# A change to a kernel

A Trainium2 kernel in raw Bass. Each change is traced through the code before it is run; then its result is given, and at the end why.

## The inputs

From the reference program:

~~~python
kernel_name = 'mk_conv_preact_d4_conv_nchw16_832dc0'
~~~

The reference program's inputs, by name, type and shape:

~~~text
x: float32 [8, 16, 512, 512]
L0_conv_w: float32 [16]
L0_conv_b: float32 [1]
L1_conv_w_real: float32 [16, 16, 3, 3]
L1_conv_w_imag: float32 [16, 16, 3, 3]
L1_conv_b_real: float32 [16]
L1_conv_b_imag: float32 [16]
L2_conv_weight_int8: float32 [16, 16, 3, 3]
L2_conv_scale_weight: float32 [16]
L2_conv_bias: float32 [16]
L3_conv_weight: float32 [16, 16, 3, 3]
~~~

## The kernel

This version passes the check below. Parts that the changes do not touch are left out, as marked.

~~~python
import concourse.bass as bass
from concourse import mybir
from contextlib import ExitStack
import numpy as np
C, H, W = 16, 512, 512
BANDS = 8
J = H // BANDS
P = 128
ITEMS = J + 1
HALF = W // 2
NQ = W // 8
NE = HALF // 2 + 1
NO = HALF // 2
GB = 3 * P
GW = 2 * 3 * GB
X_SCALE = 32.0
F_SCALE = 64.0
G_SCALE = 256.0
XH_SCALE = 2.0
Y_SCALE = 0.25
I_SCALE = 2.0 ** 14
EDGE_XH_SCALE = 0.125
EDGE_Y_SCALE = 2.0 ** -8
R_SCALE = 0.125
W_SCALE = 256.0
MAGIC = 1.5 * 2.0 ** 23
def halves(a):
    hi = a.astype(np.float16)
    return hi, (a - hi.astype(np.float64)).astype(np.float16)
def tables():
# ... lines 31 to 42 left out
    def fwd(k, length):
        n = np.arange(length).reshape(-1, P)
        a = 2 * np.pi * ((n[:, :, None] * k) % W) / W
        m = np.concatenate([np.cos(a), -np.sin(a)], -1) * F_SCALE
        m[np.abs(m) < 1e-9] = 0
        return np.stack(halves(m), 2).transpose(1, 0, 2, 3).copy()
# ... lines 49 to 51 left out
    n2 = np.arange(HALF)
    def inv(k):
        a = 2 * np.pi * ((k[:, None] * n2) % W) / W
        w = np.where(k == 0, 1.0, 2.0)[:, None] / W * I_SCALE
        m = np.stack([np.cos(a) * w, -np.sin(a) * w], 1)
        m[np.abs(m) < 1e-9] = 0
        return np.stack(halves(m), 2)
    t["inv_even"] = inv(2 * np.arange(NO))
    t["inv_odd"] = inv(2 * np.arange(NO) + 1)
    nyq = np.zeros((P, HALF), np.float16)
    nyq[P - 1] = (1.0 - 2.0 * (n2 % 2)) * I_SCALE / W
    t["inv_nyq"] = nyq
    full = np.arange(W)
    k = np.arange(NE + NO)
    wk = np.where((k == 0) | (k == HALF), 1.0, 2.0) / W
    a = 2 * np.pi * ((k[:, None] * full) % W) / W
    row0 = (p % BANDS == 0)[:, None]
    t["bias_re"] = (row0 * (wk[:, None] * np.cos(a)).sum(0)).astype(np.float32)
# ... lines 70 to 94 left out
def wait_alone(eng, sem, value, passed):
    eng.wait_ge(sem, value)
    eng.sem_inc(passed, 1)
def program(nc, x, w0, b0, w1r, w1i, b1r, b1i, w2, sw2, b2, w3, out):
    f32, f16 = mybir.dt.float32, mybir.dt.float16
    ALU = mybir.AluOpType
    ACT = mybir.ActivationFunctionType
    AX = mybir.AxisListType.X
    B = x.shape[0]
    consts = {k: nc.inline_tensor(v, name="c_" + k).ap() for k, v in tables().items()}
    gscr = nc.dram_tensor("row_weights", (ITEMS, P, GW), f16, kind="Internal").ap()
    x2s = nc.dram_tensor("after_layer1", (B, H, C, W), f32, kind="Internal").ap()
    ctx = ExitStack()
    with ctx:
        def sb(name, shape, dt=f32, c=ctx):
            return c.enter_context(nc.sbuf_tensor(name, shape, dt))
        def ps(name, shape, c=ctx):
            return c.enter_context(nc.psum_tensor(name, shape, f32))
        def sem(name, c=ctx):
            return c.enter_context(nc.semaphore(name))
        saved = sb("saved", [P, B, 3])
        ident = sb("ident", [P, P])
        chain = sem("dve_chain")
        links = [0]
        passed = sem("passed")
        class Chain:
            def __init__(self, base):
                self.base, self.n = base, 0
            def __call__(self, ins):
                self.n += 1
                ins.then_inc(chain, 1)
                nc.vector.wait_ge(chain, self.base + self.n)
        with ExitStack() as p1:
            X = sb("X", [P, J, 2, HALF], f32, p1)
# ... lines 129 to 135 left out
            bias0 = sb("bias0", [P, 1], f32, p1)
            fwd_even0 = sb("fwd_even0", [P, 1, 2, 2 * (NQ + 1)], f16, p1)
            fwd_even1 = sb("fwd_even1", [P, 1, 2, 2 * NQ], f16, p1)
            fwd_odd = sb("fwd_odd", [P, 2, 2, 2 * NO], f16, p1)
            inv_even = sb("inv_even", [P, 2, 2, HALF], f16, p1)
            inv_odd = sb("inv_odd", [P, 2, 2, HALF], f16, p1)
            inv_nyq = sb("inv_nyq", [P, HALF], f16, p1)
            biasrow = sb("biasrow", [P, W], f32, p1)
            bre = sb("bre", [P, 1], f32, p1)
            bim = sb("bim", [P, 1], f32, p1)
            hi_slot = sb("hi_slot", [P, 1], f32, p1)
            lo_slot = sb("lo_slot", [P, 1], f32, p1)
            plain_slot = sb("plain_slot", [P, 1], f32, p1)
# ... lines 149 to 151 left out
            def image_view(b):
                return x[b].rearrange("c (s j) w -> (c s) j w", s=BANDS)
            with ExitStack() as p0:
# ... lines 155 to 159 left out
                base = sb("base", [P, 3, 3, C], f32, p0)
# ... lines 161 to 176 left out
                edge_ready = sem("edge_ready", p0)
                stored = [sem(f"rows_stored{k}", p0) for k in range(2)]
                edge_stored = sem("edge_stored", p0)
                loads = [(t, consts[n]) for n, t in (
                    ("ident", ident), ("gmean1", gmean1), ("trig", trig), ("bandmask", bandmask),
                    ("chanmask", chanmask), ("fwd_even0", fwd_even0), ("fwd_even1", fwd_even1), ("fwd_odd", fwd_odd), ("inv_even", inv_even),
                    ("inv_odd", inv_odd), ("inv_nyq", inv_nyq), ("hi_slot", hi_slot), ("lo_slot", lo_slot),
                    ("plain_slot", plain_slot), ("edgemask", edgemask), ("bias_re", bias_re), ("bias_im", bias_im))]
                def spread(engine, k, h, t):
                    return engine.tensor_tensor(
                        gbuf[:, k, t, h * 3 * GB:(h + 1) * 3 * GB].rearrange("p (x s) -> p x s", s=BANDS),
                        comph[:, k, h, t].unsqueeze(2).broadcast_to([P, 144, BANDS]),
                        maskh[:, :].unsqueeze(1).broadcast_to([P, 144, BANDS]), ALU.mult)
                def whole(t):
                    return t[tuple(slice(None) for _ in t.shape)]
# ... lines 192 to 215 left out
                    def _(act):
                        act.wait_ge(setup_in, n_setup)
                        for c in range(J // 4):
                            if c:
                                act.wait_ge(loaded, 16 * c)
                            act.dma_start(Xf[:, 4 * c:4 * c + 4], image_view(0)[:, 4 * c:4 * c + 4]).then_inc(loaded, 16)
# ... lines 222 to 240 left out
                        def put(dst, k, src, sign):
                            link(nc.vector.tensor_scalar(dst[:, :, k], src, float(sign), None, ALU.mult))
# ... lines 243 to 289 left out
                    def _(pool):
                        pool.wait_ge(masks_ready, 1)
                        with pool.Fori(0, J // 4) as g:
                            for k in range(2):
                                pool.wait_ge(comp_ready, g * 2 + k + 1)
                                for t in range(2):
                                    m = spread(nc.gpsimd, k, 1, t)
                                m.then_inc(lo_ready, 1)
            with ExitStack() as pm:
# ... lines 299 to 327 left out
                sumw = sb("sumw", [P, 2, C, BANDS], f32, pm)
                xn = sb("xn", [P, 2, W], f32, pm)
                half = sb("half", [P, 2, HALF], f32, pm)
                fold = sb("fold", [P, 2, W], f32, pm)
                xt = sb("xt", [P, 2, 2, W], f16, pm)
                xh = sb("xh", [P, 2, 2, 2 * NE + 2 * (NO + 1)], f16, pm)
                yt = sb("yt", [P, 2, 2, 5 * P], f16, pm)
                gw = sb("gw", [P, 4, GW], f16, pm)
                back = sb("back", [P, 4, P], f16, pm)
                rhi = sb("rhi", [P, W], f16, pm)
                rlo = sb("rlo", [P, W], f16, pm)
                edge_back = sb("edge_back", [P, W], f16, pm)
                pT = ps("pT", [P, W], pm)
                pM = ps("pM", [P, 4, W], pm)
                pF, pY = pM[:, 0:2], pM[:, 2:4]
                pZ = ps("pZ", [P, W], pm)
                pS = ps("pS", [P, W], pm)
                pE = ps("pE", [P, W], pm)
                def s_(n):
                    return sem(n, pm)
                stored = [s_(f"tile_stored{k}") for k in range(4)]
# ... lines 349 to 354 left out
                sumw_ready, sum_done = s_("sumw_ready"), s_("sum_done")
                norm1_ready = s_("norm1_ready")
                xn_ready, half_ready, fold_ready = s_("xn_ready"), s_("half_ready"), s_("fold_ready")
                t_done, xt_hi, xt_lo = s_("t_done"), s_("xt_hi"), s_("xt_lo")
                f_done, xh_hi, xh_lo = s_("f_done"), s_("xh_hi"), s_("xh_lo")
                yt_done, yt_hi, yt_lo = s_("yt_done"), s_("yt_hi"), s_("yt_lo")
                z_done, z_free, edge_hi, edge_ready = s_("z_done"), s_("z_free"), s_("edge_hi"), s_("edge_ready")
                tile_stats = s_("tile_stats")
                pads_ready = s_("pads_ready")
                SMALL = 6
                Z_CREDIT = 4
                AHEAD = J // 4 - 3
                NEXT = 16
                block = pm.enter_context(nc.Block())
                @block.sync
                def _(sp):
                    for k in range(4):
                        sp.sem_inc(stored[k], 16)
                    def row_weights(b, u, k):
                        if isinstance(u, int) and u < 4:
                            sp.wait_ge(z_done, b * ITEMS + Z_CREDIT)
                        else:
                            sp.wait_ge(z_done, b * ITEMS + u - 3 + Z_CREDIT)
                        sp.dma_start(gw[:, k], gscr[u]).then_inc(gw_in[k], 16)
                        sp.dma_start(back[:, k], consts["back"][u]).then_inc(gw_in[k], 16)
                    def store(b, j, k, n):
                        wait_alone(sp, stored[k], (b * (J // 4) + n + 1) * 16, passed)
                        sp.wait_ge(z_free, b * ITEMS + j + 2)
                        sp.dma_start(x2s[b].rearrange("(s j) c w -> j c s w", s=BANDS)[j], Xf[:, j]).then_inc(stored[k], 16)
                    def load(b, c, more):
                        wait_alone(sp, loaded, (b * (J // 4) + c) * 16, passed)
                        wait_alone(sp, tile_stats, (b - 1) * J + c * 4 + 4, passed)
                        if more:
                            sp.dma_start(Xf[:, bass.ds(c * 4, 4)], image_view(b)[:, bass.ds(c * 4, 4)]).then_inc(loaded, 16)
                        else:
                            sp.sem_inc(loaded, 16)
                    def group(b, g, c, weights, more, skip_load=False):
                        for k in range(4):
                            j = g * 16 + 4 * c + k
                            if weights or k == 0:
                                row_weights(b, j + 4, k)
                            store(b, j, k, g * 4 + c)
                        if not skip_load:
                            load(b + 1, g * 4 + c - 1, more)
# ... lines 399 to 416 left out
                def _(pool):
                    nc.gpsimd.memset(sumw[:, :, :, :], 0.0).then_inc(pads_ready, 1)
                    nc.gpsimd.memset(xh[:, :, :, :], 0.0).then_inc(pads_ready, 1)
                    pool.wait_ge(pads_ready, 2)
                    def root(b, n):
                        pool.wait_ge(var_ready, b * 3 + n + 1)
                        nc.gpsimd.tensor_tensor(rstd[:, :], var[:, 1:2], half_pow[:, :], ALU.pow).then_inc(rstd_done, 1)
                    def sum_weights(b, j, k, first):
                        if not first:
                            pool.wait_ge(sum_done, b * J + j - 1)
                        nc.gpsimd.tensor_tensor(sumw[:, k, :, 0:3],
                                                chanmask[:, :].unsqueeze(2).broadcast_to([P, C, 3]),
                                                trig[:, j].unsqueeze(1).broadcast_to([P, C, 3]), ALU.mult).then_inc(sumw_ready, 1)
                    def folded(b, i, k):
                        pool.wait_ge(xn_ready, b * ITEMS + i + 1)
                        nc.gpsimd.tensor_tensor(half[:, k], xn[:, k, 0:HALF], xn[:, k, HALF:W], ALU.add).then_inc(half_ready, 1)
                        nc.gpsimd.tensor_tensor(fold[:, k, HALF:W], xn[:, k, 0:HALF], xn[:, k, HALF:W], ALU.subtract)
                        pool.wait_ge(half_ready, b * ITEMS + i + 1)
                        nc.gpsimd.tensor_tensor(fold[:, k, 0:P], half[:, k, 0:P], half[:, k, P:HALF], ALU.add)
                        nc.gpsimd.tensor_tensor(fold[:, k, P:HALF], half[:, k, 0:P], half[:, k, P:HALF],
                                                ALU.subtract).then_inc(fold_ready, 1)
                    with pool.Fori(0, B) as b:
                        root(b, 0)
# ... lines 440 to 451 left out
                def _(act):
                    def leaky(b, j, k):
                        act.wait_ge(lin_done, b * J + j + 1)
                        nc.scalar.activation(pM[:, k], pM[:, k], ACT.Relu, bias=relu_b[:, :],
                                             scale=relu_s[:, :]).then_inc(leaky_done, 1)
                    def squares(b, j, k):
                        act.wait_ge(x1_done, b * J + j + 1)
                        act.wait_ge(sq_done, b * J + j + 1)
                        nc.scalar.activation(unused[:, (k + 2) % 4], Xf[:, j], ACT.Square, bias=mean_x[:, 1:2],
                                             accum_out=sq1[:, bass.ds(j, 1)]).then_inc(sq_done, 1)
                    def normal(b, u, k):
                        if isinstance(u, int) and u == 0:
                            nc.scalar.activation(xn[:, k], pE[:, :], ACT.Identity, bias=bse[:, :],
                                                 scale=rstd[:, :]).then_inc(xn_ready, 1)
                        else:
                            nc.scalar.activation(xn[:, k], Xf[:, u - 1], ACT.Identity, bias=bs1[:, :],
                                                 scale=rs1[:, :]).then_inc(xn_ready, 1)
                    def step(b, i, k, on):
                        o = (k + 1) % 2
                        if on(0):
                            act.wait_ge(t_done, b * ITEMS + i + 1)
                            nc.scalar.activation(xt[:, k, 0], pT[:, :], ACT.Copy).then_inc(xt_hi, 1)
                        if on(-1):
                            normal(b, i + 1, o)
                        if on(1):
                            act.wait_ge(f_done, b * ITEMS + i)
                            scale = (EDGE_XH_SCALE / F_SCALE if isinstance(i, int) and i == 1
                                     else XH_SCALE / (X_SCALE * F_SCALE))
                            nc.scalar.activation(xh[:, o, 0, 0:2 * NE], pF[:, 0, 0:2 * NE], ACT.Copy, scale=scale)
                            nc.scalar.activation(xh[:, o, 0, 2 * NE:].rearrange("p (t m) -> p t m", t=2)[:, :, 1:],
                                                 pF[:, 1, 0:2 * NO].rearrange("p (t m) -> p t m", t=2), ACT.Copy,
                                                 scale=scale).then_inc(xh_hi, 1)
                        if on(2):
                            act.wait_ge(yt_done, b * ITEMS + i - 1)
                            scale = (EDGE_Y_SCALE / (EDGE_XH_SCALE * G_SCALE) if isinstance(i, int) and i == 2
                                     else Y_SCALE / (XH_SCALE * G_SCALE))
                            nc.scalar.activation(yt[:, k, 0], pY[:, :, :].rearrange("p a w -> p (a w)")[:, 0:5 * P],
                                                 ACT.Copy, scale=scale).then_inc(yt_hi, 1)
                        if isinstance(i, int) and i == 3:
                            act.wait_ge(z_done, b * ITEMS + 1 + Z_CREDIT)
                            nc.scalar.activation(rhi[:, :], pZ[:, :], ACT.Copy,
                                                 scale=R_SCALE / (EDGE_Y_SCALE * I_SCALE)).then_inc(edge_hi, 1)
                    act.wait_ge(pads_ready, 2)
                    act.sem_inc(sq_done, 4)
                    with act.Fori(0, B) as b:
                        act.wait_ge(scale0_ready, b + 1)
# ... lines 498 to 519 left out
                def _(pe):
                    pe.sem_inc(z_done, Z_CREDIT)
                    pe.sem_inc(y_free, 4)
                    def small(b, n, outs, lhsT, rhs):
                        pe.wait_ge(small_in, b * SMALL + n + 1)
                        nc.tensor.matmul(outs, lhsT, rhs, start=True, stop=True).then_inc(small_out, 1)
                    def mix(b, half, j, k):
                        if half == 0:
                            pe.wait_ge(y_free, b * J + j + 1)
                        elif not (isinstance(j, int) and j < 4):
                            pe.wait_ge(x1_done, b * J + j - 3)
                        else:
                            pe.wait_ge(y_free, b * J + J + j + 1)
                        nc.tensor.matmul(pM[:, k], mix0s[:, :], Xf[:, j], start=True, stop=True).then_inc(y_done, 1)
                    def row_sums(b, j, k, first, last):
                        pe.wait_ge(x1_done, b * J + j + 1)
                        pe.wait_ge(sumw_ready, b * J + j + 1)
                        nc.tensor.matmul(pE[:, :], sumw[:, k].rearrange("p c s -> p (c s)"), Xf[:, j],
                                         start=first, stop=last).then_inc(sum_done, 1)
                    def three(dst, left, right, group, first=False, last=False):
                        for n, (p, q) in enumerate(((0, 0), (0, 1), (1, 0))):
                            m = nc.tensor.matmul(dst, left(p), right(q), start=first and n == 0, stop=last and n == 2)
                        return m
                    def step(b, i, k4, on):
# ... lines 544 to 565 left out
                        if on(2):
# ... lines 567 to 585 left out
                                        g0 = d * GB + (P if r == 0 else 0)
                                        m = three(pY[:, 0, col:col + 2 * P],
                                                  lambda h, a=a: xh[:, k, h, a:a + P],
                                                  lambda h, g0=g0: gw[:, s, h * 3 * GB + g0:h * 3 * GB + g0 + 2 * P],
                                                  None, n == 0, n == 5)
                                        n += 1
                            for n, (d, a, g0) in enumerate(((0, odd[0] + 1, P), (0, odd[1] + 1, 0), (1, even[0] + 1, P))):
                                m = three(pY[:, 1, 0:P], lambda h, a=a: xh[:, k, h, a:a + P],
                                          lambda h, g=d * GB + g0: gw[:, s, h * 3 * GB + g:h * 3 * GB + g + P],
                                          None, n == 0, n == 2)
                            m.then_inc(yt_done, 1)
                        if on(3):
                            edge = isinstance(i, int) and i == 3
                            if not on(2):
                                pe.wait_ge(yt_lo, q + i - 2)
                            if not edge:
                                pe.wait_ge(z_free, q + i - 3)
                                s = (k4 + 1) % 4
                                nc.tensor.matmul(pZ[:, :], back[:, s], edge_back[:, :], start=True, stop=False)
                            for c in range(2):
                                three(pZ[:, 0:HALF], lambda h, c=c: yt[:, o, h, c * P:(c + 1) * P],
                                      lambda h, c=c: inv_even[:, c, h], None, edge and c == 0, False)
                            for h in range(2):
                                nc.tensor.matmul(pZ[:, 0:HALF], yt[:, o, h, 4 * P:5 * P], inv_nyq[:, :], start=False, stop=False)
                            for c in range(2):
                                m = three(pZ[:, HALF:W], lambda h, c=c: yt[:, o, h, (c + 2) * P:(c + 3) * P],
                                          lambda h, c=c: inv_odd[:, c, h], None, False, c == 1)
                            m.then_inc(z_done, 1)
                    groups = {}
                    def i_group(i, k4):
                        g = groups["g"]
                        return g if k4 >= 2 else g - 1
# ... lines 618 to 648 left out
                def _(dve):
                    def group_stats(link, b, n, small_n):
                        dve.wait_ge(small_out, b * SMALL + small_n + 1)
                        link(nc.vector.tensor_copy(gm[:, :], pS[:, 0:2]))
                        link(nc.vector.scalar_tensor_tensor(out=var[:, 0:1], in0=gm[:, 0:1], scalar=gm[:, 0:1], in1=gm[:, 1:2],
                                                            op0=ALU.mult, op1=ALU.subtract))
                        nc.vector.tensor_scalar(var[:, 1:2], var[:, 0:1], -1.0, 1e-5, ALU.mult, ALU.add).then_inc(var_ready, 1)
                        dve.wait_ge(rstd_done, b * 3 + n + 1)
                        link(nc.vector.tensor_tensor(rm[:, :], rstd[:, :], gm[:, 0:1], ALU.mult))
                    def extremes(link):
                        link(nc.vector.tensor_reduce(ext[:, 0:1], tmax[:, :], AX, ALU.max))
                        link(nc.vector.tensor_reduce(lk[:, 0:1], tmin[:, :], AX, ALU.min))
                    def x1_linear(b, j, k):
                        dve.wait_ge(y_done, b * 2 * J + J + j + 1)
                        nc.vector.scalar_tensor_tensor(out=Xf[:, j], in0=pM[:, k], scalar=lin0[:, :], in1=Xf[:, j],
                                                       op0=ALU.mult, op1=ALU.add).then_inc(lin_done, 1)
                    def x1_tile(b, j, k):
                        dve.wait_ge(leaky_done, b * J + j + 1)
                        nc.vector.scalar_tensor_tensor(out=Xf[:, j], in0=pM[:, k], scalar=k0[:, :], in1=Xf[:, j],
                                                       op0=ALU.add, op1=ALU.add,
                                                       accum_out=sum1[:, bass.ds(j, 1)]).then_inc(x1_done, 1)
                    def next_stats(b, n, k, c):
                        if k == 0:
                            dve.wait_ge(loaded, ((b + 1) * (J // 4) + c + 1) * 16)
                        nc.vector.bn_stats(stats_x[:, n], Xf[:, n])
                    def step(link, b, i, k, on):
                        o = (k + 1) % 2
                        q = b * ITEMS
                        if on(0):
                            dve.wait_ge(xt_hi, q + i + 1)
                            nc.vector.tensor_tensor(xt[:, k, 1], pT[:, :], xt[:, k, 0], ALU.subtract).then_inc(xt_lo, 1)
                        if on(1):
                            dve.wait_ge(xh_hi, q + i)
                            scale = (EDGE_XH_SCALE / F_SCALE if isinstance(i, int) and i == 1
                                     else XH_SCALE / (X_SCALE * F_SCALE))
                            def odd(h):
                                return xh[:, o, h, 2 * NE:].rearrange("p (t m) -> p t m", t=2)[:, :, 1:]
                            nc.vector.scalar_tensor_tensor(out=xh[:, o, 1, 0:2 * NE], in0=pF[:, 0, 0:2 * NE], scalar=scale,
                                                           in1=xh[:, o, 0, 0:2 * NE], op0=ALU.mult, op1=ALU.subtract)
                            nc.vector.scalar_tensor_tensor(out=odd(1), in0=pF[:, 1, 0:2 * NO].rearrange("p (t m) -> p t m", t=2),
                                                           scalar=scale, in1=odd(0), op0=ALU.mult,
                                                           op1=ALU.subtract).then_inc(xh_lo, 1)
                        if on(2):
                            dve.wait_ge(yt_hi, q + i - 1)
                            scale = (EDGE_Y_SCALE / (EDGE_XH_SCALE * G_SCALE) if isinstance(i, int) and i == 2
                                     else Y_SCALE / (XH_SCALE * G_SCALE))
                            nc.vector.scalar_tensor_tensor(out=yt[:, k, 1], in0=pY[:, :, :].rearrange("p a w -> p (a w)")[:, 0:5 * P],
                                                           scalar=scale, in1=yt[:, k, 0], op0=ALU.mult,
                                                           op1=ALU.subtract).then_inc(yt_lo, 1)
                        if on(3) and isinstance(i, int) and i == 3:
                            dve.wait_ge(edge_hi, b + 1)
                            link(nc.vector.scalar_tensor_tensor(out=rlo[:, :], in0=pZ[:, :], scalar=R_SCALE / (EDGE_Y_SCALE * I_SCALE),
                                                                in1=rhi[:, :], op0=ALU.mult, op1=ALU.subtract))
                            link(nc.vector.tensor_scalar(rlo[:, :], rlo[:, :], lo_slot[:, :], None, ALU.mult))
                            nc.vector.scalar_tensor_tensor(out=edge_back[:, :], in0=rhi[:, :], scalar=hi_slot[:, :],
                                                           in1=rlo[:, :], op0=ALU.mult, op1=ALU.add).then_inc(z_free, 1)
                            dve.wait_ge(xn_ready, q + 2)
                            link(nc.vector.tensor_tensor(Xf[:, 0], Xf[:, 0], biasrow[:, :], ALU.add))
                        elif on(3):
                            j = i - 4
                            out_scale = 1.0 / (Y_SCALE * I_SCALE)
                            dve.wait_ge(z_done, q + i - 2 + Z_CREDIT)
                            link(nc.vector.scalar_tensor_tensor(out=X[:, j], in0=pZ[:, 0:HALF].unsqueeze(1).broadcast_to([P, 2, HALF]),
                                                                scalar=out_scale, in1=X[:, j], op0=ALU.mult, op1=ALU.add))
                            nc.vector.scalar_tensor_tensor(out=X[:, j, 0], in0=pZ[:, HALF:W], scalar=out_scale,
                                                           in1=X[:, j, 0], op0=ALU.mult, op1=ALU.add)
                            nc.vector.scalar_tensor_tensor(out=X[:, j, 1], in0=pZ[:, HALF:W], scalar=-out_scale,
                                                           in1=X[:, j, 1], op0=ALU.mult, op1=ALU.add).then_inc(z_free, 1)
                            dve.wait_ge(z_free, q + i - 2)
                            nc.vector.bn_stats(stats[:, j], Xf[:, j])
                            nc.vector.tensor_reduce(tmax[:, bass.ds(j, 1)], Xf[:, j], AX, ALU.max)
                            nc.vector.tensor_reduce(tmin[:, bass.ds(j, 1)], Xf[:, j], AX, ALU.min).then_inc(tile_stats, 1)
                    N_IMAGE = 111
                    dve.wait_ge(pads_ready, 2)
                    for c in range(AHEAD):
                        dve.wait_ge(loaded, (c + 1) * 16)
                        for j in range(4 * c, 4 * c + 4):
                            nc.vector.bn_stats(stats_x[:, j], Xf[:, j])
                    with dve.Fori(0, B) as b:
# ... lines 728 to 801 left out
                        for i in range(4):
                            step(link, b, i, i % 2, lambda n, i=i: 0 <= i - n < ITEMS)
                        dve.sem_inc(passed, 1)
                        n0 = link.n
                        for g0, g1 in ((1, NEXT // 4), (NEXT // 4, J // 4)):
                            with dve.Fori(g0, g1) as g:
                                inner = Chain(base + n0 + (g - 1) * 4)
                                for k in range(4):
                                    step(inner, b, g * 4 + k, k % 2, lambda n: True)
                                    if g0 > 1:
                                        next_stats(b, g * 4 + k - NEXT, k, g - NEXT // 4)
                                assert inner.n == 4
                        link.n = n0 + 4 * (J // 4 - 1)
                        for i in range(J, J + 4):
                            step(link, b, i, i % 2, lambda n, i=i: 0 <= i - n < ITEMS)
                            next_stats(b, i - NEXT, i % 4, (i - NEXT) // 4)
                        wait_alone(dve, tile_stats, (b + 1) * J, passed)
                        link(nc.vector.bn_aggr(mv[:, :], stats[:, :, :].rearrange("p j s -> p (j s)")))
                        nc.vector.scalar_tensor_tensor(out=mv[:, 1:2], in0=mv[:, 0:1], scalar=mv[:, 0:1], in1=mv[:, 1:2],
# ... lines 821 to 831 left out
        RING = 8
        LAG = 4
        OUT = 5
        with ExitStack() as p2:
            X = sb("X2", [P, J, W], f32, p2)
# ... lines 837 to 856 left out
            def load_chunk(engine, b, c, k):
                engine.dma_start(X[:, bass.ds(c * 4, 4)],
                                 x2s[b].rearrange("(j s) c w -> (s c) j w", s=BANDS)[:, bass.ds(c * 4, 4)]).then_inc(loaded[k], 16)
            with ExitStack() as p0:
# ... lines 861 to 873 left out
                with nc.Block() as block:
# ... lines 875 to 877 left out
                        def load(dst, src):
                            nonlocal n
                            n += 16
                            sp.dma_start(dst, src).then_inc(in_, 16)
# ... lines 882 to 900 left out
                    def _(act):
                        act.wait_ge(in_, n_in)
                        for c in range(J // 4):
                            load_chunk(act, 0, c, c % 2)
# ... lines 905 to 950 left out
                    def _(pe):
                        pe.wait_ge(in_, n_in)
                        pe.wait_ge(to_pe, 1)
                        nc.tensor.matmul(pS[0:1, 0:P], amax[:, 0:1], ident[:, :], start=True, stop=True).then_inc(from_pe, 1)
                        pe.wait_ge(to_pe, 2)
                        nc.tensor.matmul(pS[:, 256:257], ones[:, :], arow[:, 1:2], start=True, stop=True).then_inc(from_pe, 1)
                        nc.tensor.matmul(pS[:, 384:384 + 3 * B], perm[:, :], saved[:, :, :].rearrange("p b n -> p (b n)"),
                                         start=True, stop=True).then_inc(from_pe, 1)
            with ExitStack() as pm:
# ... lines 960 to 976 left out
                bs3 = sb("bs3", [P, 1], f32, pm)
                def s_(n):
                    return sem(n, pm)
                pads_ready = s_("pads2_ready")
# ... lines 981 to 993 left out
                def on2(i):
                    return lambda n: 0 <= i - n < J
                def on3(i):
                    return lambda n: (0 <= i - n < NORM3) if n == 0 else (1 <= i - n <= J)
# ... lines 998 to 1001 left out
                    def load(b, c, k):
                        load_chunk(sp, b, c, k)
# ... lines 1004 to 1007 left out
                        def taps(rows):
                            return bass.AP(tensor=rows.tensor, offset=rows.offset, ap=[[RING * (W + 2), C], [1, 3], [1, W]])
# ... lines 1010 to 1016 left out
                    def halos3(b, i, k, on):
                        above, below = (k + 1) % RING, (k - 1) % RING
                        sp.wait_ge(hi_ready, b * NORM3 + i + 1)
                        sp.wait_ge(lo_ready, b * NORM3 + i + 1)
                        if on(-1):
                            sp.dma_start(xhalo[0:3 * C, above], xs[P - C:P, k]).then_inc(xhalo_in[above], 16)
                        if on(1):
                            sp.dma_start(xhalo[3 * C:6 * C, below], xs[0:C, k]).then_inc(xhalo_in[below], 16)
                    def store(b, v, k):
                        t = 0 if isinstance(v, int) and v == J else v
                        wait_alone(sp, x4_ready, b * J + v, passed)
                        sp.dma_start(out[b].rearrange("c (j s) w -> j s c w", s=BANDS)[t], result[:, k]).then_inc(out_stored[k], 16)
                    def step3(b, i, k, on, more, chunk=None):
                        if on(0):
                            halos3(b, i, k, on)
                        if on(OUT):
                            store(b, i - OUT, (k - OUT) % 4)
                            if more and chunk is not None:
                                load(b + 1, chunk, 0 if k == (OUT + 3) % RING else 1)
# ... lines 1036 to 1043 left out
                        def chunk_of(g, k):
                            return g * 2 + (k - OUT - 3) // 4 if (k - OUT) % 4 == 3 else None
# ... lines 1046 to 1068 left out
                    def circular(b, i, k):
                        pool.wait_ge(xn_ready, b * NORM3 + i + 1)
                        nc.gpsimd.tensor_tensor(xn[:, k, 0:1], xn[:, k, W:W + 1], one_col[:, :], ALU.mult)
                        nc.gpsimd.tensor_tensor(xn[:, k, W + 1:W + 2], xn[:, k, 1:2], one_col[:, :],
                                                ALU.mult).then_inc(pads3_ready, 1)
# ... lines 1074 to 1080 left out
                def _(act):
                    def step2(b, i, k, on):
                        if on(0):
                            if not (isinstance(i, int) and i < 4):
                                wait_alone(act, q_ready, b * J + i - 3, passed)
                            nc.scalar.activation(scaled[:, k % 4], X[:, i], ACT.Identity, bias=qbias[:, bass.ds(b, 1)],
                                                 scale=qscale[:, bass.ds(b, 1)]).then_inc(scaled_ready, 1)
                        if on(OUT + 1):
                            j = i - OUT - 1
                            act.wait_ge(sq3_done, b * J + j + 1)
                            act.wait_ge(x3_ready, b * J + j + 1)
                            nc.scalar.activation(unused[:, (k - OUT - 1) % 4], X[:, j], ACT.Square, bias=bias2[:, :],
                                                 accum_out=sq3[:, bass.ds(j, 1)]).then_inc(sq3_done, 1)
                    def add_bias(t):
                        nc.scalar.activation(X[:, t], X[:, t], ACT.Identity, bias=bias2[:, :]).then_inc(bias_added, 1)
                    def step3(b, i, k, on):
                        if on(0):
# ... lines 1098 to 1104 left out
                            nc.scalar.activation(xn[:, k % 2, 1:W + 1], X[:, t], ACT.Identity, bias=bs3[:, :],
                                                 scale=rs3[:, :]).then_inc(xn_ready, 1)
                        t = i - 1
                        if not isinstance(t, int) or 0 <= t < NORM3:
# ... lines 1109 to 1136 left out
                def _(pe):
                    pe.sem_inc(conv2_done, CONV2_CREDIT)
                    def step2(b, i, k, on, g):
                        if on(LAG):
                            v, slot = i - LAG, (k - LAG) % RING
                            pe.wait_ge(qhalo_in[slot], (b * (J // RING) + g + (k - LAG) // RING + 1) * 32)
                            pe.wait_ge(q_ready, b * J + v + 1)
                            if not (isinstance(v, int) and v < 4):
                                pe.wait_ge(x3_ready, b * J + v - 3)
                            bank = pC[:, slot % 4]
                            for d in range(3):
                                nc.tensor.matmul(bank, taps2[:, d], q[:, slot, d:d + W], start=d == 0, stop=False)
                            nc.tensor.matmul(bank, halo2[:, :], qhalo[:, slot], start=False, stop=True).then_inc(conv2_done, 1)
                    def step3(b, i, k, on, g):
                        if on(LAG):
# ... lines 1152 to 1163 left out
                    with pe.Fori(0, B) as b:
# ... lines 1165 to 1171 left out
                        pe.wait_ge(stats_in, b + 1)
                        nc.tensor.matmul(pS[:, 0:2], gmean2[:, :], mv[:, :], start=True, stop=True).then_inc(stats_out, 1)
                        for i in range(RING + 1):
                            step3(b, i, i % RING, on3(i), i // RING)
# ... lines 1176 to 1183 left out
                def _(dve):
                    N_IMAGE = 7
# ... lines 1186 to 1201 left out
                    def step3(b, i, k, on, g):
                        t = i - 1
                        if not isinstance(t, int) or 0 <= t < NORM3:
                            dve.wait_ge(hi_ready, b * NORM3 + t + 1)
                            nc.vector.tensor_tensor(xs[:, (k - 1) % RING, 1], xn[:, (k - 1) % 2], xs[:, (k - 1) % RING, 0],
                                                    ALU.subtract).then_inc(lo_ready, 1)
                        if on(OUT):
                            v = i - OUT
# ... lines 1210 to 1250 left out
_INS = ["x", "w0", "b0", "w1r", "w1i", "b1r", "b1i", "w2", "sw2", "b2", "w3"]
def layouts(i):
    def spectrum(w):
        return np.ascontiguousarray(np.transpose(w, (0, 2, 3, 1))[:, ::-1, ::-1]).reshape(C, 144)
# ... lines 1255 to 1268 left out
def kernel(**inputs):
# ... lines 1270 to 1275 left out
    for name in _INS:
        a = np.ascontiguousarray(given[name])
        arrays[f"in_{name}_dram"] = a
        args.append(nc.dram_tensor(f"in_{name}_dram", a.shape, _mybir.dt.from_np(a.dtype), kind="ExternalInput").ap())
    o = nc.dram_tensor("out_0_dram", given["x"].shape, _mybir.dt.float32, kind="ExternalOutput").ap()
# ... lines 1281 to 1284 left out
~~~

## The check

Each version is built for the chip and then run in the instruction-level simulator with its race detector on. The run must end, and the outputs must be finite and agree with the reference within bounds. A version can fail by a data race, a semaphore race, a deadlock, NaN or inf, wrong values, a read of memory that it has not written, or a refusal by the build. The simulator fills memory that was never written with NaN and refuses most reads of bytes that still belong to an earlier tile.

## Change 1, to the kernel above

~~~diff
--- before.py
+++ after.py
@@ -58,9 +58,6 @@
         return np.stack(halves(m), 2)
     t["inv_even"] = inv(2 * np.arange(NO))
     t["inv_odd"] = inv(2 * np.arange(NO) + 1)
-    nyq = np.zeros((P, HALF), np.float16)
-    nyq[P - 1] = (1.0 - 2.0 * (n2 % 2)) * I_SCALE / W
-    t["inv_nyq"] = nyq
     full = np.arange(W)
     k = np.arange(NE + NO)
     wk = np.where((k == 0) | (k == HALF), 1.0, 2.0) / W
@@ -139,7 +136,6 @@
             fwd_odd = sb("fwd_odd", [P, 2, 2, 2 * NO], f16, p1)
             inv_even = sb("inv_even", [P, 2, 2, HALF], f16, p1)
             inv_odd = sb("inv_odd", [P, 2, 2, HALF], f16, p1)
-            inv_nyq = sb("inv_nyq", [P, HALF], f16, p1)
             biasrow = sb("biasrow", [P, W], f32, p1)
             bre = sb("bre", [P, 1], f32, p1)
             bim = sb("bim", [P, 1], f32, p1)
@@ -180,7 +176,7 @@
                 loads = [(t, consts[n]) for n, t in (
                     ("ident", ident), ("gmean1", gmean1), ("trig", trig), ("bandmask", bandmask),
                     ("chanmask", chanmask), ("fwd_even0", fwd_even0), ("fwd_even1", fwd_even1), ("fwd_odd", fwd_odd), ("inv_even", inv_even),
-                    ("inv_odd", inv_odd), ("inv_nyq", inv_nyq), ("hi_slot", hi_slot), ("lo_slot", lo_slot),
+                    ("inv_odd", inv_odd), ("hi_slot", hi_slot), ("lo_slot", lo_slot),
                     ("plain_slot", plain_slot), ("edgemask", edgemask), ("bias_re", bias_re), ("bias_im", bias_im))]
                 def spread(engine, k, h, t):
                     return engine.tensor_tensor(
@@ -331,7 +327,9 @@
                 fold = sb("fold", [P, 2, W], f32, pm)
                 xt = sb("xt", [P, 2, 2, W], f16, pm)
                 xh = sb("xh", [P, 2, 2, 2 * NE + 2 * (NO + 1)], f16, pm)
-                yt = sb("yt", [P, 2, 2, 5 * P], f16, pm)
+                yt = sb("yt", [P, 2, 2, 4 * P], f16, pm)
+                nyq2 = sb("nyq2", [P, 2, 2], f32, pm)
+                nyq = sb("nyq", [P, 2, 2], f32, pm)
                 gw = sb("gw", [P, 4, GW], f16, pm)
                 back = sb("back", [P, 4, P], f16, pm)
                 rhi = sb("rhi", [P, W], f16, pm)
@@ -358,6 +356,7 @@
                 t_done, xt_hi, xt_lo = s_("t_done"), s_("xt_hi"), s_("xt_lo")
                 f_done, xh_hi, xh_lo = s_("f_done"), s_("xh_hi"), s_("xh_lo")
                 yt_done, yt_hi, yt_lo = s_("yt_done"), s_("yt_hi"), s_("yt_lo")
+                nyq_ready, z_whole = s_("nyq_ready"), s_("z_whole")
                 z_done, z_free, edge_hi, edge_ready = s_("z_done"), s_("z_free"), s_("edge_hi"), s_("edge_ready")
                 tile_stats = s_("tile_stats")
                 pads_ready = s_("pads_ready")
@@ -485,10 +484,16 @@
                             act.wait_ge(yt_done, b * ITEMS + i - 1)
                             scale = (EDGE_Y_SCALE / (EDGE_XH_SCALE * G_SCALE) if isinstance(i, int) and i == 2
                                      else Y_SCALE / (XH_SCALE * G_SCALE))
-                            nc.scalar.activation(yt[:, k, 0], pY[:, :, :].rearrange("p a w -> p (a w)")[:, 0:5 * P],
+                            nc.scalar.activation(yt[:, k, 0], pY[:, 0],
                                                  ACT.Copy, scale=scale).then_inc(yt_hi, 1)
+                        if on(3):
+                            act.wait_ge(z_done, b * ITEMS + i - 2 + Z_CREDIT)
+                            act.wait_ge(nyq_ready, b * ITEMS + i - 2)
+                            for n in range(2):
+                                m = nc.scalar.activation(pZ[:, n:HALF:2], pZ[:, n:HALF:2], ACT.Identity, bias=nyq[:, o, n:n + 1])
+                            m.then_inc(z_whole, 1)
                         if isinstance(i, int) and i == 3:
-                            act.wait_ge(z_done, b * ITEMS + 1 + Z_CREDIT)
+                            act.wait_ge(z_whole, b * ITEMS + 1)
                             nc.scalar.activation(rhi[:, :], pZ[:, :], ACT.Copy,
                                                  scale=R_SCALE / (EDGE_Y_SCALE * I_SCALE)).then_inc(edge_hi, 1)
                     act.wait_ge(pads_ready, 2)
@@ -589,10 +594,12 @@
                                                   lambda h, g0=g0: gw[:, s, h * 3 * GB + g0:h * 3 * GB + g0 + 2 * P],
                                                   None, n == 0, n == 5)
                                         n += 1
-                            for n, (d, a, g0) in enumerate(((0, odd[0] + 1, P), (0, odd[1] + 1, 0), (1, even[0] + 1, P))):
-                                m = three(pY[:, 1, 0:P], lambda h, a=a: xh[:, k, h, a:a + P],
-                                          lambda h, g=d * GB + g0: gw[:, s, h * 3 * GB + g:h * 3 * GB + g + P],
-                                          None, n == 0, n == 2)
+                            terms = [(d, a, g0, h) for d, a, g0 in ((0, odd[0] + P, P), (0, odd[1] + P, 0), (1, even[0] + P, P))
+                                     for h in range(2)]
+                            for n, (d, a, g0, h) in enumerate(terms):
+                                g1 = h * 3 * GB + d * GB + g0
+                                m = nc.tensor.matmul(pY[:, 1, 0:2], gw[:, s, g1:g1 + P], xh[:, k, :, a],
+                                                     start=n == 0, stop=n == 5)
                             m.then_inc(yt_done, 1)
                         if on(3):
                             edge = isinstance(i, int) and i == 3
@@ -605,8 +612,6 @@
                             for c in range(2):
                                 three(pZ[:, 0:HALF], lambda h, c=c: yt[:, o, h, c * P:(c + 1) * P],
                                       lambda h, c=c: inv_even[:, c, h], None, edge and c == 0, False)
-                            for h in range(2):
-                                nc.tensor.matmul(pZ[:, 0:HALF], yt[:, o, h, 4 * P:5 * P], inv_nyq[:, :], start=False, stop=False)
                             for c in range(2):
                                 m = three(pZ[:, HALF:W], lambda h, c=c: yt[:, o, h, (c + 2) * P:(c + 3) * P],
                                           lambda h, c=c: inv_odd[:, c, h], None, False, c == 1)
@@ -692,9 +697,13 @@
                             dve.wait_ge(yt_hi, q + i - 1)
                             scale = (EDGE_Y_SCALE / (EDGE_XH_SCALE * G_SCALE) if isinstance(i, int) and i == 2
                                      else Y_SCALE / (XH_SCALE * G_SCALE))
-                            nc.vector.scalar_tensor_tensor(out=yt[:, k, 1], in0=pY[:, :, :].rearrange("p a w -> p (a w)")[:, 0:5 * P],
+                            link(nc.vector.tensor_scalar(nyq2[:, k], pY[:, 1, 0:2], scale * I_SCALE / W, None, ALU.mult))
+                            nc.vector.scalar_tensor_tensor(out=yt[:, k, 1], in0=pY[:, 0],
                                                            scalar=scale, in1=yt[:, k, 0], op0=ALU.mult,
                                                            op1=ALU.subtract).then_inc(yt_lo, 1)
+                            nc.vector.tensor_tensor(nyq[:, k, 0:1], nyq2[:, k, 0:1], nyq2[:, k, 1:2], ALU.add)
+                            nc.vector.scalar_tensor_tensor(out=nyq[:, k, 1:2], in0=nyq2[:, k, 0:1], scalar=-1.0, in1=nyq2[:, k, 1:2],
+                                                           op0=ALU.mult, op1=ALU.subtract).then_inc(nyq_ready, 1)
                         if on(3) and isinstance(i, int) and i == 3:
                             dve.wait_ge(edge_hi, b + 1)
                             link(nc.vector.scalar_tensor_tensor(out=rlo[:, :], in0=pZ[:, :], scalar=R_SCALE / (EDGE_Y_SCALE * I_SCALE),
@@ -707,7 +716,7 @@
                         elif on(3):
                             j = i - 4
                             out_scale = 1.0 / (Y_SCALE * I_SCALE)
-                            dve.wait_ge(z_done, q + i - 2 + Z_CREDIT)
+                            dve.wait_ge(z_whole, q + i - 2)
                             link(nc.vector.scalar_tensor_tensor(out=X[:, j], in0=pZ[:, 0:HALF].unsqueeze(1).broadcast_to([P, 2, HALF]),
                                                                 scalar=out_scale, in1=X[:, j], op0=ALU.mult, op1=ALU.add))
                             nc.vector.scalar_tensor_tensor(out=X[:, j, 0], in0=pZ[:, HALF:W], scalar=out_scale,
@@ -718,7 +727,7 @@
                             nc.vector.bn_stats(stats[:, j], Xf[:, j])
                             nc.vector.tensor_reduce(tmax[:, bass.ds(j, 1)], Xf[:, j], AX, ALU.max)
                             nc.vector.tensor_reduce(tmin[:, bass.ds(j, 1)], Xf[:, j], AX, ALU.min).then_inc(tile_stats, 1)
-                    N_IMAGE = 111
+                    N_IMAGE = 176
                     dve.wait_ge(pads_ready, 2)
                     for c in range(AHEAD):
                         dve.wait_ge(loaded, (c + 1) * 16)
@@ -805,13 +814,13 @@
                         n0 = link.n
                         for g0, g1 in ((1, NEXT // 4), (NEXT // 4, J // 4)):
                             with dve.Fori(g0, g1) as g:
-                                inner = Chain(base + n0 + (g - 1) * 4)
+                                inner = Chain(base + n0 + (g - 1) * 8)
                                 for k in range(4):
                                     step(inner, b, g * 4 + k, k % 2, lambda n: True)
                                     if g0 > 1:
                                         next_stats(b, g * 4 + k - NEXT, k, g - NEXT // 4)
-                                assert inner.n == 4
-                        link.n = n0 + 4 * (J // 4 - 1)
+                                assert inner.n == 8
+                        link.n = n0 + 8 * (J // 4 - 1)
                         for i in range(J, J + 4):
                             step(link, b, i, i % 2, lambda n, i=i: 0 <= i - n < ITEMS)
                             next_stats(b, i - NEXT, i % 4, (i - NEXT) // 4)
~~~

### Trace

1. The diff in order.
 - `tables` and the SBUF list: `inv_nyq` goes, also from `loads`.
 - `yt` shrinks from 5·P to 4·P columns. `nyq2` and `nyq`, [P,2,2] fp32, are new. Semaphores `nyq_ready` and `z_whole` are new.
 - ACT `step`: the yt read becomes `pY[:, 0]`. A new `on(3)` block adds a bias in place to `pZ` even and odd columns. The `rhi` wait becomes `z_whole`.
 - PE: the Nyquist product becomes six matmuls into `pY[:, 1, 0:2]`, and two inverse matmuls on `pZ` go.
 - DVE: a linked `tensor_scalar` to `nyq2`, two ops to `nyq`, and the wait moves from `z_done` to `z_whole`.
 - `N_IMAGE` 111→176, inner chain 4→8.

2. Algebra of the product. The old stationary `xh[..., a:a+P]` with a = odd[0]+1 put frequency m on partition m, and `inv_nyq` was nonzero only on row 127, so only column odd[0]+1+127 = odd[0]+P mattered. The new index is `odd[0] + P`; likewise even[0]+P, which is 128 past the base, the last of NE = 129. Operands are swapped: stationary `gw[:, s, g1:g1+P]` is [P,128], moving `xh[:, k, :, a]` is [P,2] (hi, lo), output [128,2]. The offset `g1 = h*3*GB + d*GB + g0` is the old one. Column 0 is xh_hi·(g_hi+g_lo), column 1 is xh_lo·(g_hi+g_lo). Their sum is the old three terms plus lo·lo, which is slightly more exact.

3. Scaling. Old contribution to pZ: scale·pY·(±I_SCALE/W). New: `nyq2 = pY * scale*I_SCALE/W`; `nyq[0]` = n0+n1; `nyq[1]` = −n0−n1. The old sign `1 - 2*(n2 % 2)` is + on even and − on odd columns, and ACT adds `nyq[:, o, n]` to `pZ[:, n:HALF:2]`, n = 0, 1. Each slice has 128 columns, inside 0..255. The edge item uses its own scale at i == 2, and pZ for it is in EDGE_Y_SCALE·I_SCALE units. The values agree.

4. Flags and legality on PE. `start=n == 0, stop=n == 5` with six terms is one group, alone in bank pM[3]; the pY[:,0] groups lie in pM[2]. All 128 partitions of columns 0:2 are written. fp16 operands start on 2-byte multiples. Moving width 2 is legal. Removing the two `start=False, stop=False` matmuls leaves the pZ start (edge c == 0, or the `back` matmul) and the stop at c == 1 in place. All DVE and ACT writes into PSUM are fp32, a 4-byte dtype, as the Trainium skill's PSUM page requires; bias `nyq[:, o, n:n+1]` is a [P,1] SBUF operand.

5. Does DVE read `nyq2` too early? The Trainium skill's VectorE page warns that a same-engine read after write can be stale. The writer is inside `link(...)`, which increments `chain` and waits for it. Both readers come after that. The two `nyq` writes touch different columns, and neither reads the other.

6. Can ACT read `nyq[..., 0:1]`, whose writer carries no increment? `nyq_ready` rides on the following DVE instruction. The VectorE queue is strict FIFO, and the two ops sit adjacent. The first `xh` lo write followed by `xh_lo` has the same form, and PE consumes both. The completion of the second covers the first.

7. Counts. Item n has its yt part at step n+2 and its z part at step n+3. At step i, ACT `on(3)` handles item i−3, so z_done must reach b·65+(i−2)+4 and nyq_ready b·65+(i−2).
 - i = 3: z_done 5, nyq_ready 1 (DVE step 2 made it).
 - i = 34: 36 and 32.
 - i = 67: 69 and 65, the last item, 64.
 Slot: DVE wrote k = (i−1)%2; ACT reads o = (i%2+1)%2, the same. At i = 3 both are slot 0.

8. Can DVE overwrite a `nyq` slot still being read? The slot written at step i is read at ACT step i+1 and rewritten at DVE step i+2. DVE step i+1 waits `z_whole` for that item, or for the edge waits `edge_hi`, which ACT raises after waiting `z_whole`. Closed across images too, as DVE passes step 67 first.

9. Bank pZ. PE raises `z_done` on its last matmul, ACT modifies, `z_whole` follows on the second activation, DVE reads, then `z_free`. PE step i+1 waits `z_free` q+(i+1)−3 = q+i−2, the count after item i−3. For the edge, ACT's `rhi` read waits `z_whole` b·65+1, so the read after write on ACT is fenced. PE, ACT and DVE never meet on this bank. Bank pM[3]: DVE's `tensor_scalar` precedes the `yt_lo` instruction in the queue and is waited by its link, so `yt_lo` still signals that pY is free; the PE wait before overwriting is partly unseen.

10. Could the new ACT wait close a cycle? ACT step i now needs PE's z of step i. That needs yt_lo and z_free from DVE step i−1, which need ACT step i−1. `nyq_ready` comes from DVE step i−1. The ACT work of step i behind xt_hi, xh_hi and yt_hi, which DVE step i needs, precedes the new wait; `z_whole` and the edge's `edge_hi`, which DVE step i also needs, come after it. DVE's edge `xn_ready` q+2 is met by `normal` at ACT step 0. Nothing printed makes PE step i need something after the wait. One place is unseen: ACT's own tail loop. Formerly its last needed step was 66 (`on(2)` for item 64); now 67 is required. DVE's tail is `range(J, J + 4)`, ending at 67; ACT's range is in left-out lines and cannot be judged.

11. Chain totals. One new link per item at `on(2)`: steps 2, 3 give 2; steps 4..63 give 60; steps 64..66 give 3; total 65. 111+65 = 176. Per group of four, 4 z links + 4 new = 8, matching `(g - 1) * 8`, the assert, and `8 * (J // 4 - 1)`. The base for image b+1 therefore starts where b ended.

12. Semaphores and space. `nyq_ready` is raised only by DVE and `z_whole` only by ACT. `z_done` keeps its single incrementer, PE, and SP's waits are untouched; DVE's dropped wait is implied through `z_whole`. SBUF use falls: −512 B for `inv_nyq`, −1024 B for `yt`, +32 B. No printed reader of `inv_nyq` or `yt[..., 4P:]` remains; slices stop at (c+2+1)·P = 4·P.

13. Weighing. The riskiest new access is the in-place ACT update of `pZ` between PE and DVE; it is closed by `act.wait_ge(z_done, ...)` before and `dve.wait_ge(z_whole, q + i - 2)` after. Algebra, slots and chain counts agree. Remaining doubt lies with the unseen ACT tail range. The forecast is that the version passes.

Verdict before the run: it passes the check (chance of passing: 86 in 100).

### Result

The version passed the check.

## Why change 1 passed

A near version failed with a data race:

~~~text
PsumBankConflict: PSUM bank conflict (core 0): PE WRITE(pM) and the earlier DVE READ(pM) both use PSUM bank 4, partitions 0-31, and nothing orders them: the earlier instruction is DVE instruction #667 and engine PE is only synchronized with DVE instructions through #666.
Prior Instruction I-4659 : DVE TensorScalarPtr out=[dt.float32@nyq2_set:[[2, 128], [1, 2]]] in=[dt.float32@pM_set+1536:[[2048, 128], [1, 2]], 0.00390625] op0=AluOpType.mult reverse0=False op1=AluOpType.bypass reverse1=False apply_transpose=False is_tensor_scalar_addr=False is_scalar_tensor_tensor=False is_tensor_tensor_scan=False negate_second_output=False  update:S[dve_chain]++1
[cut]
~~~

From that version to this one:

~~~diff
--- before.py
+++ after.py
@@ -329,5 +329,5 @@
                 xh = sb("xh", [P, 2, 2, 2 * NE + 2 * (NO + 1)], f16, pm)
                 yt = sb("yt", [P, 2, 2, 4 * P], f16, pm)
-                nyq2 = sb("nyq2", [P, 2], f32, pm)
+                nyq2 = sb("nyq2", [P, 2, 2], f32, pm)
                 nyq = sb("nyq", [P, 2, 2], f32, pm)
                 gw = sb("gw", [P, 4, GW], f16, pm)
@@ -698,10 +698,10 @@
                             scale = (EDGE_Y_SCALE / (EDGE_XH_SCALE * G_SCALE) if isinstance(i, int) and i == 2
                                      else Y_SCALE / (XH_SCALE * G_SCALE))
+                            link(nc.vector.tensor_scalar(nyq2[:, k], pY[:, 1, 0:2], scale * I_SCALE / W, None, ALU.mult))
                             nc.vector.scalar_tensor_tensor(out=yt[:, k, 1], in0=pY[:, 0],
                                                            scalar=scale, in1=yt[:, k, 0], op0=ALU.mult,
                                                            op1=ALU.subtract).then_inc(yt_lo, 1)
-                            link(nc.vector.tensor_scalar(nyq2[:, :], pY[:, 1, 0:2], scale * I_SCALE / W, None, ALU.mult))
-                            nc.vector.tensor_tensor(nyq[:, k, 0:1], nyq2[:, 0:1], nyq2[:, 1:2], ALU.add)
-                            nc.vector.scalar_tensor_tensor(out=nyq[:, k, 1:2], in0=nyq2[:, 0:1], scalar=-1.0, in1=nyq2[:, 1:2],
+                            nc.vector.tensor_tensor(nyq[:, k, 0:1], nyq2[:, k, 0:1], nyq2[:, k, 1:2], ALU.add)
+                            nc.vector.scalar_tensor_tensor(out=nyq[:, k, 1:2], in0=nyq2[:, k, 0:1], scalar=-1.0, in1=nyq2[:, k, 1:2],
                                                            op0=ALU.mult, op1=ALU.subtract).then_inc(nyq_ready, 1)
                         if on(3) and isinstance(i, int) and i == 3:
~~~

The change splits DVE's single read of `pY`, a view of the PSUM tensor `pM`, into two. `nyq2` is filled from `pY[:, 1, 0:2]`, which is bank `pM[3]`, while `yt` reads `pY[:, 0]`, which is `pM[2]`. PE likely learns that DVE has finished with `pY` from `yt_lo`: its wait before the overwrite is on left-out lines, and the one printed wait on `yt_lo` stands before the reads of `yt`. Both reads must then be complete when it rises.

Here `link(nc.vector.tensor_scalar(nyq2[:, k], pY[:, 1, 0:2], ...))` stands before the instruction that carries `.then_inc(yt_lo, 1)`, and the link makes DVE wait for that read first.

In the near version the same read stood after `yt_lo`. Its message names DVE #667, reading `pM_set+1536` (3·512, so `pM[3]`), with PE synchronized only through #666, likely the `yt_lo` instruction. The factor 0.00390625 = 2^-8 is the edge item's scale times `I_SCALE / W`, so this is the read at i == 2. The PE write is cut from the message; likely it is the next item's product. The link there raised only `dve_chain`, on which no printed PE line waits.

The rule comes from the message: an unordered PE write and DVE read of one bank is a conflict. The Trainium skill's PSUM page says the same of one bank and quadrant, where hardware raises an error instead of arbitrating. The near version on a chip: not run.

The trace in hindsight. The forecast was right. Step 9 decided it: `tensor_scalar` precedes the `yt_lo` instruction and is waited by its link, so `yt_lo` still means that `pY` is free. Step 13 ranked the in-place `pZ` update as riskiest, while the near version broke on `pM[3]`; both places were closed. The recounts hold: 65 new links and 111+65 = 176, 8 per group of four, z_done 5, 36 and 69 at i = 3, 34 and 67. Step 10 left ACT's tail range open and step 9 the PE wait before overwriting `pM[3]`, both on left-out lines; the pass settles both for the simulator only.

To carry over. When a change adds a read of a PSUM bank on an engine that already signals "done reading" with a semaphore, check that the new read completes before that increment; a link on a semaphore private to the reader does not order the writing engine.
